# A change to a kernel

A Trainium2 kernel in raw Bass. Each change is traced through the code before it is run; then its result is given, and at the end why.

## The inputs

From the reference program:

~~~python
kernel_name = 'mk_gnn_preln_d4_gnn_r16_9cd523'
~~~

The reference program's inputs, by name, type and shape:

~~~text
x: float32 [625, 512]
src: int32 [20000]
dst: int32 [20000]
edge_weight: float32 [20000]
node_vec1: float32 [625, 1]
L0_gnn_W_conv: float32 [512, 128]
L0_gnn_b_conv: float32 [128]
L0_gnn_W_lin: float32 [128, 512]
L0_gnn_b_lin: float32 [512]
L1_gnn_W_l: float32 [512, 512]
L1_gnn_W_r: float32 [512, 512]
L1_gnn_b: float32 [512]
L2_gnn_f_w1: float32 [64, 16]
L2_gnn_f_b1: float32 [16]
L2_gnn_f_w2: float32 [16, 16]
L2_gnn_f_b2: float32 [16]
L2_gnn_s1_w: float32 [4, 16, 512]
L2_gnn_s1_b: float32 [4, 512]
L2_gnn_b1_w: float32 [4, 16, 512]
L2_gnn_b1_b: float32 [4, 512]
L2_gnn_wq: float32 [4, 512, 512]
L2_gnn_bq: float32 [4, 512]
L2_gnn_wk: float32 [4, 512, 512]
L2_gnn_bk: float32 [4, 512]
L2_gnn_wv: float32 [4, 512, 512]
L2_gnn_bv: float32 [4, 512]
L2_gnn_wo: float32 [4, 512, 512]
L2_gnn_bo: float32 [4, 512]
L2_gnn_s2_w: float32 [4, 16, 512]
L2_gnn_s2_b: float32 [4, 512]
L2_gnn_b2_w: float32 [4, 16, 512]
L2_gnn_b2_b: float32 [4, 512]
L2_gnn_m_w1: float32 [4, 512, 512]
L2_gnn_m_b1: float32 [4, 512]
L2_gnn_m_w2: float32 [4, 512, 512]
L2_gnn_m_b2: float32 [4, 512]
L3_gnn_W_f: float32 [512, 4, 64]
L3_gnn_att_src_f: float32 [4, 64]
L3_gnn_att_dst_f: float32 [4, 64]
L3_gnn_bias_f: float32 [256]
L3_gnn_W_b: float32 [512, 4, 64]
L3_gnn_att_src_b: float32 [4, 64]
L3_gnn_att_dst_b: float32 [4, 64]
L3_gnn_bias_b: float32 [256]
L3_gnn_W_fuse: float32 [512, 512]
L3_gnn_b_fuse: float32 [512]
L3_gnn_bn_gamma: float32 [512]
L3_gnn_bn_beta: float32 [512]
~~~

## The kernel

This version passes the check below. Parts that the changes do not touch are left out, as marked.

~~~python
from collections import namedtuple
from contextlib import ExitStack
import numpy as np
import concourse.bass as bass
from concourse import mybir
F32 = mybir.dt.float32
F32R = mybir.dt.float32r
BF16 = mybir.dt.bfloat16
F16 = mybir.dt.float16
I32 = mybir.dt.int32
ALU = mybir.AluOpType
ACT = mybir.ActivationFunctionType
AX = mybir.AxisListType
P = 128
N = 625
NT = (N + P - 1) // P
NP = NT * P
TAIL = N - (NT - 1) * P
HALF = NP // 2
D = 512
KT = D // P
# ... lines 22 to 33 left out
HEADS = 4
DH = D // HEADS
L3H = 4
L3C = D // (2 * L3H)
# ... lines 38 to 42 left out
RING = 6
STAGE = 4
OUTER = 2
# ... lines 46 to 48 left out
PRE_BIG = ["src", "w", "base", "dst"] + [f"l0_{t}" for t in range(NT)] + ["z1", "cond", "hall"]
MID_BIG = ["degw", "agg"] + [f"l1_{t}" for t in range(NT)] + ["degc"]
# ... lines 51 to 54 left out
def attention_order(scores_first):
    steps = []
    for k in range(HEADS * NT + LAG):
        scores = [("S", k)] if k < HEADS * NT else []
        kk = k - LAG
        turned = [("T", kk)] if kk >= 0 else []
        for what, behind in (("PVa", PVA_AT), ("PVb", PVB_AT)):
            if kk >= behind and (kk - behind) % NT == 0:
                turned.insert(-1, (what, (kk - behind) // NT))
        steps += scores + turned if scores_first else turned + scores
    return steps + [("PVb", HEADS - 1)]
ATT = attention_order(True)
ATT_ACT = attention_order(False)
BLOCK_BIG = (FIRST_NORM + [f"q{h}" for h in range(HEADS)] + [f"k{h}" for h in range(HEADS)]
# ... lines 69 to 71 left out
PAIR = [TURN[2 * p] // 2 for p in range(NJ // 2)]
# ... lines 73 to 77 left out
PRE_ROW = ["vec", "brow"] + [f"o{t}" for t in range(NT)]
MID_ROW = [f"z{t}" for t in range(NT)] + sum([[f"r{t}", f"a{t}"] for t in range(NT)], [])
# ... lines 80 to 84 left out
assert PRE_BIG.index("hall") == len(PRE_BIG) - 1 and PRE_BIG.index("hall") % NBIG == 2
# ... lines 86 to 88 left out
BIG0 = {n: i for i, n in enumerate(PRE_BIG + MID_BIG)}
BIGB = len(BIG0)
BIGBLK = {n: BIGB + i for i, n in enumerate(BLOCK_BIG)}
BIG3 = {n: BIGB + BLOCKS * len(BLOCK_BIG) + i for i, n in enumerate(L3_BIG)}
ROW0 = {n: i for i, n in enumerate(PRE_ROW + MID_ROW)}
ROWB = len(ROW0)
# ... lines 95 to 101 stand in the diff
VECS = 3 * BLOCKS * KT + 4 * KT + 1
RING_L3 = RING_BLK + BLOCKS * PERBLK
S_COND = 2 + 2 * KT
S_BLK = S_COND + 4
S_PERBLK = PERBLK + 4
S_L3 = S_BLK + BLOCKS * S_PERBLK - 4
assert PERBLK % RING == 0 and S_PERBLK % STAGE == 0 and S_COND % OUTER == 0 and S_L3 % OUTER == 0
WV, WQ, WK, WO, W1, W2 = (KT * i for i in range(6))
LN_L1, LN_IN, LN_BLK = NT, 2 * NT, 3 * NT
LN_FIRST = LN_IN + 1
# ... lines 112 to 118 stand in the diff
    ctx = ExitStack()
    with ctx:
        def sb(name, shape, dt):
            return ctx.enter_context(nc.sbuf_tensor(name, shape, dt))
        def sem(name):
            return ctx.enter_context(nc.semaphore(name))
        x = sb("x", [P, NT, D], F32)
        z = sb("z", [P, NT, D], F32)
        arena1 = sb("arena1", [P, 2 * 2 * HEADS * NP], F32R)
        arena2 = sb("arena2", [P, 2 * NT * D], F32R)
        arena3 = sb("arena3", [P, 2 * NT * NP], F32R)
        acc = sb("acc", [P, NT * NP + NT * NJ // 2 * 3 * L3C], F32)
        mask = sb("mask", [P, NT, NP], F32)
        ringw = sb("ringw", [P, RING, 2, D], F32R)
        raw = sb("raw", [P, OUTER, D], F32)
        condw = sb("condw", [P, 4, D], F32R)
        condT = sb("condT", [P, NP], F32R)
        bias = sb("bias", [P, 3, D], F32)
        xn = sb("xn", [P, 2, D], F32)
# ... lines 138 to 157 left out
        flag = sb("flag", [P, 4, NT], F32)
        nsmax = sb("nsmax", [P, HEADS * NT], F32)
        den = sb("den", [P, HEADS * NT], F32)
        rden = sb("rden", [P, HEADS * NT], F32)
# ... lines 162 to 180 left out
        yT = arena3[:, 0:2 * KT * NP].rearrange("p (s k n) -> p s k n", s=2, k=KT)
        pT = arena3[:, :].rearrange("p (s k n) -> p s k n", s=2, k=NT)
        staged = [raw[:, i, :] for i in range(OUTER)] + [xn[:, i, :] for i in range(STAGE - OUTER)] + [bias[:, i, :] for i in range(3)]
        qT = arena1[:, 0:2 * HEADS * NP].rearrange("p (s k n) -> p s k n", s=2, k=HEADS)
        kT = arena1[:, 2 * HEADS * NP:4 * HEADS * NP].rearrange("p (s k n) -> p s k n", s=2, k=HEADS)
        adj = arena1[:, 0:2 * NT * NP].rearrange("p (s k n) -> p s k n", s=2, k=NT)
        vrow = arena2[:, :].rearrange("p (s k n) -> p s k n", s=2, k=NT)
        h0 = arena1[:, 2 * NT * NP:2 * NT * NP + 2 * NT * P].rearrange("p (s k n) -> p s k n", s=2, k=NT)
        BC0 = 2 * NT * NP + 2 * NT * P
        bc_hl = arena1[:, BC0:BC0 + 2 * P].rearrange("p (s n) -> p s n", s=2)
        AT0 = 2 * 2 * HEADS * NP - 2 * NP
        aT = arena1[:, AT0:AT0 + 2 * NP].rearrange("p (s n) -> p s n", s=2)
        zrow = arena1[:, 0:2 * NT * D].rearrange("p (s k n) -> p s k n", s=2, k=NT)
        w_r = [arena1[:, 2 * NT * D + 2 * D * k:2 * NT * D + 2 * D * (k + 1)].rearrange("p (s n) -> p s n", s=2) for k in range(KT)]
        adjc = [[arena2[:, (4 * i + t) * NP:(4 * i + t + 1) * NP] for t in range(4)] + [arena3[:, (8 + i) * NP:(9 + i) * NP]]
                for i in range(2)]
        adjacc = acc[:, 0:NT * 2 * ACCW].rearrange("p (t c n) -> p t c n", t=NT, c=2)
        cnt_acc = adjacc[:, :, 0, 0:NP]
        w_acc = adjacc[:, :, 1, 0:NP]
        hot_src = [m[:, :, :].rearrange("p t n -> p (t n)").bitcast(BF16)[:, b * CH * NP:(b + 1) * CH * NP].rearrange(
            "p (j n) -> p j n", j=CH) for m in (mask, z) for b in range(2)]
        hot_abs = [mask[:, NT - 1, :].bitcast(BF16)[:, b * NP:(b + 1) * NP] for b in range(2)]
        tmp64 = [mask[0:2 * NF, i, :] for i in range(NT)]
        pbuf = acc[:, 0:4 * NP].rearrange("p (b n) -> p b n", b=4)
        rbuf = acc[:, 4 * NP:6 * NP].rearrange("p (b n) -> p b n", b=2)
        ybuf = acc[:, 6 * NP:6 * NP + 2 * D].rearrange("p (b n) -> p b n", b=2)
        vbuf = acc[:, 6 * NP + 2 * D:6 * NP + 4 * D].rearrange("p (b n) -> p b n", b=2)
        t1 = w_acc[:, 0:2, 0:D]
        t2 = hot_dst[:, :, :, :].rearrange("p b j n -> p (b j n)").bitcast(F32)[:, 0:2 * D].rearrange("p (b n) -> p b n", b=2)
        maskT = acc[:, 0:NT * NP].rearrange("p (t n) -> p t n", t=NT)
        spare32 = hot_dst[:, :, :, :].rearrange("p b j n -> p (b j n)").bitcast(F32)
        wraw = spare32[:, 0:D].rearrange("p (k n) -> p k n", k=2)
        att = spare32[:, D:2 * D].rearrange("p (i n) -> p i n", i=2)
        wsum = spare32[:, 2 * D:2 * D + KT * 2 * NJ].rearrange("p (k i j) -> p k i j", k=KT, i=2)
        wprod = acc[:, 6 * NP + 4 * D:6 * NP + 6 * D].rearrange("p (i k n) -> p i k n", i=2, k=2)
# ... lines 216 to 221 left out
        scr = [arena1[:, i * NP:(i + 1) * NP] for i in range(2)]
# ... lines 223 to 230 left out
        combT = yT
# ... lines 232 to 238 left out
        psum = ctx.enter_context(nc.psum_tensor("psum", [P, 2 * NBIG + NROW, D], F32))
# ... lines 240 to 256 left out
        def brow(u):
            return row[u % NROW][:, :]
        big_full = sem("big_full")
        big_read = sem("big_read")
        row_full = sem("row_full")
        row_read = sem("row_read")
        raw_ld = [sem(f"raw_ld{i}") for i in range(STAGE + 3)]
        split_done = sem("split_done")
# ... lines 265 to 294 left out
        whi_up = sem("whi_up")
        wlo_up = sem("wlo_up")
        chi_up = sem("chi_up")
        clo_up = sem("clo_up")
        dpow_up = sem("dpow_up")
        dinv_up = sem("dinv_up")
# ... lines 301 to 316 left out
        ln_up = sem("ln_up")
        clamp_up = sem("clamp_up")
        pen_up = sem("pen_up")
        mask_up = sem("mask_up")
# ... lines 321 to 330 left out
        shi_up = sem("shi_up")
# ... lines 332 to 379 left out
        sh_up = sem("sh_up")
        fn_up = sem("fn_up")
        y_full = sem("y_full")
        y_up = sem("y_up")
        stored = sem("stored")
# ... lines 385 to 392 stand in the diff
            for b in range(BLOCKS - 1):
                dmas |= {S_BLK + b * S_PERBLK + PERBLK + i: 6 for i in range(4)}
            return sum(16 * dmas.get(i, 1) for i in range(n + 1) if slot(i) == slot(n))
        LD_PERBLK = ld_count(S_BLK + S_PERBLK) - ld_count(S_BLK)
        PV_COLS = {"PVa": slice(0, ROW_SPLIT[0]), "PVb": slice(ROW_SPLIT[0], NP)}
        def ringpart(m):
            return ringw[:, m % RING, 0, :], ringw[:, m % RING, 1, :]
# ... lines 400 to 426 left out
        def mask_of(st, j):
            return mask[:, st, :] if j < L3H else maskT[:, st, :]
        def pool_l3(g, rstd_of, rest):
            def item(i):
                if i < 2:
                    n = S_L3 + i
                    at = slice(2 * i, 2 * i + 2)
                    g.wait_ge(shi_up, n + 1)
                    g.tensor_tensor(wb[:, 1, at, 0:L3H * L3C], staged[slot(n)].rearrange("p (k c) -> p k c", k=2),
                                    wb[:, 0, at, 0:L3H * L3C].bitcast(F32), ALU.subtract).then_inc(split_done, 1)
                else:
                    rest(S_L3 + i, ringpart(RING_L3 + i - 2))
# ... lines 439 to 472 left out
        def act_l3(act, high, turned_relu):
# ... lines 474 to 502 left out
            def second_branch(i):
                act.wait_ge(misc_full, MISC[f"vb{i}"] + 1)
                if i == 0:
                    act.wait_ge(split_done, S_L3 + 5)
# ... lines 507 to 534 left out
            def last_high(h):
                k, at = PAIR[3], slice(h * HALF, (h + 1) * HALF)
                act.wait_ge(combd_up, h + 2)
                act.activation(combT[:, 0, k, at], comb[:, k, at], ACT.Identity, bias=l3col[:, 0, k:k + 1]).then_inc(comb_hi_up, 1)
# ... lines 539 to 560 left out
            for n in range(NJ * NT):
                i, st = divmod(n, NT)
                j = TURN[i]
                if n in DVE_ADDS:
                    act.wait_ge(emd_up, DVE_ADDS.index(n) + 1)
                else:
                    act.wait_ge(em_up, n + 1 - sum(d < n for d in DVE_ADDS))
# ... lines 568 to 593 left out
        def pe_l3(pe, turn_norm):
            w = L3H * L3C
            def hidden_and_own(t):
# ... lines 597 to 601 left out
                if t == 0:
                    pe.wait_ge(split_done, S_L3 + 2)
                    pe.wait_ge(watt_up, 4 * BLOCKS + 2)
                pe.wait_ge(big_read, BIG3[f"l3_{t}"] + 1)
                row_mm(pe, brow(u)[:, 0:wide_w],
                       sum([parts(tile_of(yT, k, t), [wb[:, s, k, :] for s in range(2)]) for k in range(KT)], [])).then_inc(h_full, 1)
            def hidden(t):
                u = ROW3[f"Hf{t}"]
                pe.wait_ge(h_read, NT + t - NROW + 1)
                pe.wait_ge(split_done, S_L3 + 4)
                def weight(k):
                    return [r[:, (k % 2) * w:(k % 2 + 1) * w] for r in ringpart(RING_L3 + k // 2)]
                row_mm(pe, brow(u)[:, 0:w], sum([parts(tile_of(yT, k, t), weight(k)) for k in range(KT)], [])).then_inc(h_full, 1)
# ... lines 615 to 652 left out
            def fuse(o, pairs):
                ks = [PAIR[p] for p in pairs]
                pe.wait_ge(split_done, S_L3 + KT + o + 1)
# ... lines 656 to 748 left out
        def dve_l3(dve, step, relu_rest, l3_norm):
            f32 = lambda ap: ap.bitcast(F32)
            def own(t):
                u = ROW3[f"Hb{t}"]
                dve.wait_ge(h_full, t + 1)
                dve.tensor_copy(l3s[:, 0:2, t, :], brow(u)[:, L3H * L3C:wide_w].rearrange("p (i j) -> p i j", i=2)).then_inc(acol_up, 1)
# ... lines 755 to 798 left out
            def branches(n):
# ... lines 800 to 807 left out
                if n == 2:
                    dve.wait_ge(split_done, S_L3 + 2 * KT)
# ... lines 810 to 826 left out
            def last_rest(h):
                k, at = PAIR[3], slice(h * HALF, (h + 1) * HALF)
# ... lines 829 to 885 left out
            def result(ts, at, y):
                dve.tensor_tensor(x[:, ts, at], x[:, ts, at], y, ALU.add).then_inc(y_up, 1)
# ... lines 888 to 891 left out
            at = slice(0, 2 * P)
# ... lines 893 to 897 left out
            for o, y in ((2, y2), (3, y3)):
                at = slice(o * P, (o + 1) * P)
# ... lines 900 to 952 left out
        def _(sp):
# ... lines 954 to 966 left out
            def stage(n, src, it=0):
                if n >= S_L3:
                    if 2 <= n - S_L3 < 5:
                        sp.wait_ge(xb_up, NT + BLOCKS * 2 * NT)
                    else:
# ... lines 972 to 981 stand in the diff
                    to = to.rearrange("p (k c) -> p k c", k=src.shape[1])
                sp.dma_start(to, src).then_inc(raw_ld[slot(n)], 16)
            def stage_cond(n, w, b, extra, it=0):
                before = n - (OUTER if slot(n) < OUTER else STAGE)
                sp.wait_ge(split_done, before + 1 + it * S_PERBLK)
                for i in range(4):
                    sp.dma_start(staged[slot(n)][32 * i:32 * i + C16, :], w).then_inc(raw_ld[slot(n)], 16)
                sp.dma_start(staged[slot(n)][C16:P:32, :], b.unsqueeze(0).broadcast_to([4, D])).then_inc(raw_ld[slot(n)], 16)
                c = extra.shape[1]
                sp.dma_start(staged[slot(n)][C16 + 1:P:32, :].rearrange("p (k c) -> p k c", c=c),
                             extra[0:4, :].unsqueeze(1).broadcast_to([4, D // c, c])).then_inc(raw_ld[slot(n)], 16)
# ... lines 993 to 999 left out
            stage(Q_CONV, columns(a["L0_gnn_W_conv"], 0))
            stage(Q_LIN, a["L0_gnn_W_lin"])
# ... lines 1002 to 1005 left out
            for b in ("L3_gnn_bias_f", "L3_gnn_bias_b", "L3_gnn_b_fuse", "L3_gnn_bn_gamma", "L3_gnn_bn_beta", "L0_gnn_b_conv"):
                v = a[b].rearrange("(k p) -> k p", p=P)
                sp.dma_start(vec[v0:v0 + v.shape[0], :], v).then_inc(vec_ld, 16)
                v0 += v.shape[0]
            assert v0 == VECS
# ... lines 1011 to 1023 stand in the diff
                        if it:
                            sp.wait_ge(watt_up, 4 * it)
                        else:
                            sp.wait_ge(l1p_up, NT)
                            sp.wait_ge(x_up, NT)
# ... lines 1029 to 1033 left out
                    for i in range(KT):
                        src = columns(by_col[q][it], i) if q in by_col else by_row[q][it][i * P:(i + 1) * P, :]
                        stage(S_BLK + q + i, src, it)
            for i, w in enumerate((a["L3_gnn_W_b"], a["L3_gnn_W_f"])):
                for j in range(2):
                    stage(S_L3 + 2 * i + j, w[2 * j * P:2 * (j + 1) * P].rearrange("(k p) h c -> p k (h c)", p=P))
            for i in range(KT):
                stage(S_L3 + KT + i, columns(a["L3_gnn_W_fuse"], i))
            finish(sp)
        def pool_l2(g, rstd_of, rest, rest_cond):
            for it in range(BLOCKS):
                def rests(q, first, last):
                    for i in range(first, last):
                        rest(S_BLK + q + i, ringpart(RING_BLK + q + i), it)
# ... lines 1048 to 1066 left out
                for k in range(HEADS * NT):
                    wait_apart(g, rden_up, it * HEADS * NT + k + 1)
                    g.tensor_scalar(pbuf[:, k % 4, :], pbuf[:, k % 4, :], rden[:, k:k + 1], flag[:, 1, k % NT:k % NT + 1],
# ... lines 1070 to 1078 left out
                for i in range(4 if it < BLOCKS - 1 else 0):
                    tile = LN_BLK + (it + 1) * 2 * NT + i
                    rest_cond(S_BLK + PERBLK + i, i, it, behind=tile - 2 if i >= 2 else None)
# ... lines 1082 to 1084 left out
        def _(g):
# ... lines 1086 to 1119 left out
            def rest(n, to, it=0):
                g.wait_ge(shi_up, n + 1 + it * S_PERBLK)
                g.tensor_tensor(to[1], staged[slot(n)], to[0].bitcast(F32), ALU.subtract).then_inc(split_done, 1)
            def rest_cond(n, kind, it=0, behind=None):
                if behind is None:
                    g.wait_ge(split_done, n + it * S_PERBLK)
                else:
                    g.wait_ge(rstd_up, behind + 1)
                r = staged[slot(n)]
                to = condw[:, kind, :]
                g.wait_ge(shi_up, n + 1 + it * S_PERBLK)
                lo = slice(P // 2, P)
                g.tensor_tensor(to[lo, :], r[lo, :], to[lo, :].bitcast(F32), ALU.subtract).then_inc(split_done, 1)
                g.wait_ge(split_done, n + 1 + it * S_PERBLK)
            for t in range(NT):
                rstd_of(t, t)
            for m in range(2):
                rest(m, ringpart(m))
            for t in range(NT):
                g.wait_ge(xn_up, t + 1)
                g.wait_ge(row_read, ROW0["brow"] + 1)
# ... lines 1141 to 1143 left out
            with g.Fori(0, passes + 1) as kp:
                with g.Fori(0, NG // HOT) as gi:
                    for b in range(HOT):
                        gr = gi * HOT + b
                        c = kp * NG + gr + 1
                        hot = hot_dst[:, b, :, 0:WIN]
                        g.wait_ge(hot_dst_up, c)
                        for i in range(3):
                            ins = g.tensor_tensor(
# ... lines 1153 to 1174 stand in the diff
                rstd_of(LN_FIRST + 2 * t, NT + t)
            pool_l2(g, rstd_of, rest, rest_cond)
            pool_l3(g, rstd_of, rest)
        def act_turned(act, ln, t, b):
            u = BIGBLK[f"t{ln}_{t}"]
            act.wait_ge(big_full, u + b * len(BLOCK_BIG) + 1)
            act.activation(yT[:, 0, :, t * P:(t + 1) * P], bflat(u)[:, 0:D].rearrange("p (k n) -> p k n", k=KT),
# ... lines 1182 to 1185 left out
        def act_l2(act, high):
            def turned(ln, t, b):
                act_turned(act, ln, t, b)
            for it in range(BLOCKS):
                nb, nr = it * len(BLOCK_BIG), it * len(BLOCK_ROW)
                def highs(q, first, last):
                    for i in range(first, last):
                        high(S_BLK + q + i, ringpart(RING_BLK + q + i)[0], it)
# ... lines 1194 to 1196 left out
                if it:
                    act.wait_ge(row_full, ROWB + nr)
# ... lines 1199 to 1213 left out
                for i, to in enumerate((qT, kT)):
                    for h in range(HEADS):
# ... lines 1216 to 1219 left out
                        n = i * HEADS + h + 2
                        highs((WK, WO, W1)[n // KT], n % KT, n % KT + 1)
                for what, k in ATT_ACT:
# ... lines 1223 to 1226 left out
                    elif what == "T":
# ... lines 1228 to 1231 left out
                    else:
                        u, at = BIGBLK[f"{what}{k}"], PV_COLS[what]
                        act.wait_ge(big_full, u + nb + 1)
                        act.activation(qT[:, 0, k, at], big[u % NBIG][:, 0, 0:at.stop - at.start], ACT.Copy).then_inc(ohi_up, 1)
                for t in range(NT):
                    turned(1, t, it)
                    if t == 2:
                        act.wait_ge(row_full, ROWBLK["wo4"] + nr + 1)
# ... lines 1240 to 1242 left out
                if it == BLOCKS - 1:
                    act.wait_ge(big_read, BIGBLK[f"S{HEADS * NT - 1}"] + nb + 1)
                    for t in range(NT):
                        act.activation(mask[:, t, :], mask[:, t, :], ACT.Identity, bias=flag[:, 3, t:t + 1], scale=DH ** -0.5).then_inc(m3_up, 1)
                for o in range(KT):
# ... lines 1248 to 1251 left out
                    for i in ((), (), (0,), (1, 2, 3))[o] if it < BLOCKS - 1 else ():
                        high(S_BLK + PERBLK + i, condw[:, i, :], it)
                if it < BLOCKS - 1:
                    for i in range(2):
                        high(S_BLK + S_PERBLK + i, ringpart(RING_BLK + i)[0], it)
                    turned(0, 0, it + 1)
        @block.scalar
        def _(act):
            def high(n, to, it=0):
                act.wait_ge(raw_ld[slot(n)], ld_count(n) + it * LD_PERBLK)
                act.activation(to, staged[slot(n)], ACT.Copy).then_inc(shi_up, 1)
# ... lines 1263 to 1269 left out
            for m in range(2):
                high(m, ringpart(m)[0])
            act.wait_ge(emb_up, 1)
            act.activation(tmp64[4], tmp64[3], ACT.Sin).then_inc(sin_done, 1)
            def turned_relu(u, i, t):
                act.wait_ge(big_full, u + 1)
                act.activation(yT[:, 0, :, t * P:(t + 1) * P], bflat(u)[:, 0:D].rearrange("p (k n) -> p k n", k=KT),
                               ACT.Relu).then_inc(yhi_up, 1)
            for t in range(NT):
                turned_relu(BIG0[f"l0_{t}"], t, t)
            act.wait_ge(big_read, BIG0["z1"] + 1)
            act.activation(mask[0:C16, 2, :], mask[0:C16, 1, :], ACT.Sigmoid).then_inc(sig_done, 1)
            act.activation(ones_r[:, :], ones[:, :], ACT.Copy).then_inc(sig_done, 1)
            for m in range(2, 4):
                high(m, ringpart(m)[0])
# ... lines 1285 to 1292 left out
                        act.activation(hot_abs[b % 2], iota16[:, :], ACT.Abs, bias=src_col[:, CH - 1, bass.ds(g, 1)], scale=-1.0).then_inc(hot_abs_up, 1)
                        act.wait_ge(hot_abs_up, kp * NG + g + 1)
                        act.activation(hot_src[b][:, CH - 1, :], hot_abs[b % 2], ACT.Relu, bias=1.0, scale=-1.0).then_inc(hot_act_up, 1)
            act.wait_ge(acc_up, 3)
            for t in range(NT):
# ... lines 1298 to 1305 stand in the diff
                    act.wait_ge(h0lo_up, t - 1)
                act.activation(h0[:, 0, t, :], own_part(BIG0["hall"], t), ACT.Copy, scale=degs[:, 3, t:t + 1]).then_inc(h0hi_up, 1)
            u = BIG0["agg"]
# ... lines 1309 to 1329 stand in the diff
            def entry(t):
# ... lines 1331 to 1341 stand in the diff
                    act_turned(act, 0, t - 2, 0)
                entry(t)
                for i in (2 * t - 4, 2 * t - 3) if t in (2, 3) else ():
                    high(S_BLK + WV + i, ringpart(RING_BLK + WV + i)[0])
            act_l2(act, high)
            act_l3(act, high, turned_relu)
# ... lines 1348 to 1353 left out
        def row_mm(pe, to, terms):
            for i, (l, r) in enumerate(terms):
                ins = pe.matmul(to, l, r, start=(i == 0), stop=(i == len(terms) - 1))
            return ins
        def parts(l, r):
            return [(l[0], r[0]), (l[0], r[1]), (l[1], r[0])]
        def free_big(pe, u, it=0):
            if u >= NBIG:
                pe.wait_ge(big_read, u - NBIG + 1 + it)
        def free_row(pe, u, it=0):
# ... lines 1364 to 1369 left out
        def wcol(m, k):
            return [w[:, k * P:(k + 1) * P] for w in ringpart(m)]
        def tile_of(t2, k, t):
            return [t2[:, s, k, t * P:(t + 1) * P] for s in range(2)]
        def both(t2, k):
            return [t2[:, s, k, :] for s in range(2)]
        def pe_cond(pe, ln, t, b):
            u = BIGBLK[f"c{ln}_{t}"]
            free_big(pe, u, b * len(BLOCK_BIG))
            if t == 0:
                pe.wait_ge(split_done, S_COND + 2 * ln + 2 + b * S_PERBLK)
            for i in range(2):
                ins = pe.matmul(big[u % NBIG][:, i, :], condT[:, t * P:(t + 1) * P], condw[:, 2 * ln + i, :], start=True, stop=True)
# ... lines 1383 to 1388 left out
        def pe_l2(pe, turn_norm):
# ... lines 1390 to 1393 left out
            for it in range(BLOCKS):
                nb, nr, ns = it * len(BLOCK_BIG), it * len(BLOCK_ROW), it * S_PERBLK
                def values(t):
# ... lines 1397 to 1399 left out
                    if t == 0:
                        pe.wait_ge(split_done, S_BLK + WV + KT + ns)
                    row_mm(pe, brow(u)[:, :], sum([parts(tile_of(yT, k, t), ringpart(RING_BLK + WV + k)) for k in range(KT)], [])).then_inc(
# ... lines 1403 to 1414 left out
                for i in range(2):
                    for h in range(HEADS):
# ... lines 1417 to 1419 left out
                        pe.wait_ge(split_done, S_BLK + q + 1 + ns)
                        wide_mm(pe, u, sum([parts(wcol(RING_BLK + q, k), both(yT, k)) for k in range(KT)], [])).then_inc(big_full, 1)
                def row_terms(name, t, left, w, pieces):
                    pe.wait_ge(split_done, S_BLK + w + pieces[-1] + 1 + ns)
# ... lines 1424 to 1431 left out
                def out_end(t):
                    pe.wait_ge(big_read, BIGBLK["PVa3" if t < 3 else "PVb3"] + nb + 1)
                    row_terms("wo", t, qT, WO, range(KT - 1, KT)).then_inc(row_full, 1)
                def hidden_end(t):
                    pe.wait_ge(hlo_up, (it + 1) * KT)
                    row_terms("m2_", t, kT, W2, range(KT - 1, KT)).then_inc(row_full, 1)
                for what, k in ATT:
# ... lines 1439 to 1445 left out
                    if what == "S":
                        h, t = k // NT, k % NT
                        pe.wait_ge(big_read, BIGBLK[f"k{h}"] + nb + 1)
                        wide_mm(pe, u, parts(tile_of(qT, h, t), both(kT, h))).then_inc(big_full, 1)
                    elif what == "T":
                        pe.wait_ge(pn_up, it * HEADS * NT + k + 1)
                        turn(pe, u, pbuf[:, k % 4, :], NT).then_inc(big_full, 1)
                    else:
                        at = PV_COLS[what]
# ... lines 1455 to 1468 left out
                for o in range(KT):
                    u = BIGBLK[f"m{o}"]
                    free_big(pe, u, nb)
                    pe.wait_ge(split_done, S_BLK + W1 + o + 1 + ns)
# ... lines 1473 to 1494 left out
        def _(pe):
# ... lines 1496 to 1518 left out
            pe.transpose(brow(u)[:, 0:VECS], vec[:, :], ident[0:VECS, 0:VECS]).then_inc(row_full, 1)
# ... lines 1520 to 1529 left out
            pe.wait_ge(split_done, Q_LIN + 1)
            row_mm(pe, brow(u)[:, :], parts([bc_hl[:, 0, :], bc_hl[:, 1, :]], ringpart(Q_LIN))).then_inc(row_full, 1)
# ... lines 1532 to 1534 left out
            wide_mm(pe, u, [(f_w2[:, :], mask[0:C16, 3, :])]).then_inc(big_full, 1)
            u = BIG0["hall"]
            free_big(pe, u)
            pe.wait_ge(split_done, Q_CONV + 1)
            pe.wait_ge(big_read, BIG0[f"l0_{NT - 1}"] + 1)
            for t in range(NT):
                ins = row_mm(pe, own_part(u, t), sum([parts(tile_of(yT, k, t), wcol(Q_CONV, k)) for k in range(KT)], []))
            ins.then_inc(big_full, 1)
            pe.wait_ge(big_read, BIG0["hall"])
# ... lines 1544 to 1564 left out
            def column_sums(name, ready, tile_parts):
                u = BIG0[name]
                free_big(pe, u)
                for st in range(NT):
                    pe.wait_ge(ready, st + 1)
                    for i, m in enumerate(tile_parts(st)):
                        for to, at in zip(dsum(u), (slice(0, 3 * P), slice(3 * P, NP))):
                            ins = pe.matmul(to, ones_r[:, :], m[:, at], start=(st == 0 and i == 0), stop=(st == NT - 1 and i == 1))
# ... lines 1573 to 1575 left out
            u = BIG0["agg"]
            free_big(pe, u)
            for st in range(NT):
                pe.wait_ge(h0lo_up, st + 1)
                for i, (l, r) in enumerate(parts(both(h0, st), both(adj, st))):
# ... lines 1581 to 1584 left out
            def out_rows(t):
                u = ROW0[f"o{t}"]
                free_row(pe, u)
                if t < 2:
                    pe.wait_ge(acc_up, 5)
                else:
                    pe.wait_ge(big_read, BIG0["agg"] + 1)
                row_mm(pe, brow(u)[:, :], parts([aT[:, s, t * P:(t + 1) * P] for s in range(2)], ringpart(Q_LIN))).then_inc(row_full, 1)
# ... lines 1593 to 1601 stand in the diff
                row_mm(pe, brow(u)[:, :], sum([parts(tile_of(yT, k, t), [w_r[k][:, s, :] for s in range(2)]) for k in range(KT)], [])).then_inc(row_full, 1)
            def mean(t):
                u = ROW0[f"a{t}"]
                free_row(pe, u)
                row_mm(pe, brow(u)[:, :], sum([parts([adjc[s][st][:, t * P:(t + 1) * P] for s in range(2)], both(zrow, st)) for st in range(NT)], [])).then_inc(row_full, 1)
            for t in range(3):
                out_rows(t)
            turn_norm(BIG0["l1_0"], LN_L1, 0)
            out_rows(3)
            turn_norm(BIG0["l1_1"], LN_L1 + 1, 1)
            out_rows(4)
            for t in range(2, NT):
                turn_norm(BIG0[f"l1_{t}"], LN_L1 + t, t)
                left(t - 2)
# ... lines 1616 to 1622 stand in the diff
                if t == 0:
                    pe.wait_ge(row_read, ROW0["z4"] + 1)
                mean(t)
                if t == 1:
                    pe_cond(pe, 0, 0, 0)
# ... lines 1628 to 1635 left out
        def dve_first(dve, f32):
            def norm_tile(ln, t, b):
                return (LN_BLK + b * 2 * NT + ln * NT + t if b or ln else LN_FIRST + 2 * t), (NT + ln * NT + t) % (2 * NT)
# ... lines 1639 to 1654 left out
            def turned_rest(ln, t, b):
                u = BIGBLK[f"t{ln}_{t}"]
                dve.wait_ge(yhi_up, 2 * NT + b * 2 * NT + ln * NT + t + 1)
                dve.tensor_tensor(yT[:, 1, :, t * P:(t + 1) * P], bflat(u)[:, 0:D].rearrange("p (k n) -> p k n", k=KT),
                                  f32(yT[:, 0, :, t * P:(t + 1) * P]), ALU.subtract).then_inc(big_read, 1)
            return First(norm_tile, centred, scaled, turned_rest)
        def dve_l2(dve, tile_sums, tile_moments, tile_stats, entry_stats, f32, relu_rest, l3_norm):
            dve.wait_ge(mask_up, NT)
            norm_tile, centred, scaled, turned_rest = dve_first(dve, f32)
            for it in range(BLOCKS):
                nb, nr = it * len(BLOCK_BIG), it * len(BLOCK_ROW)
                def residual(name, t, xb):
                    u = ROWBLK[f"{name}{t}"]
                    dve.wait_ge(row_full, u + nr + 1)
                    dve.wait_ge(xb_up, xb)
                    dve.tensor_tensor(z[:, t, :], brow(u)[:, :], z[:, t, :], ALU.add).then_inc(row_read, 1)
# ... lines 1671 to 1677 left out
                def values(t):
                    u = ROWBLK[f"v{t}"]
                    dve.wait_ge(bias_ld, 48 * it + 48)
                    dve.wait_ge(row_full, u + nr + 1)
                    if t >= 2:
                        dve.wait_ge(vlo_up, it * NT + t - 1)
                    dve.tensor_tensor(vbuf[:, t % 2, :], brow(u), bias[:, 0, :], ALU.add).then_inc(
# ... lines 1685 to 1707 left out
                for i, to in enumerate((qT, kT)):
                    for h in range(HEADS):
                        u = BIGBLK["qk"[i] + str(h)]
                        dve.wait_ge(qkhi_up, it * 2 * HEADS + i * HEADS + h + 1)
# ... lines 1712 to 1714 left out
                for what, k in ATT + [("last", 0)]:
# ... lines 1716 to 1732 left out
                    elif what in PV_COLS:
# ... lines 1734 to 1736 left out
                        u, at = BIGBLK[f"{what}{k}"], PV_COLS[what]
                        dve.wait_ge(ohi_up, it * 2 * HEADS + 2 * k + 1 + (what == "PVb"))
                        dve.tensor_tensor(qT[:, 1, k, at], big[u % NBIG][:, 0, 0:at.stop - at.start], f32(qT[:, 0, k, at]), ALU.subtract).then_inc(big_read, 1)
# ... lines 1740 to 1781 left out
                if it == BLOCKS - 1:
# ... lines 1783 to 1785 left out
                    dve.wait_ge(row_full, ROWBLK["wo4"] + nr + 1)
# ... lines 1787 to 1790 left out
                    for t in range(NT):
                        u = ROWBLK[f"m2_{t}"]
                        dve.wait_ge(row_full, u + nr + 1)
                        dve.wait_ge(xz_up, t + 1)
                        dve.tensor_tensor(x[:, t, :], brow(u)[:, :], z[:, t, :], ALU.add).then_inc(row_read, 1)
                        dve.wait_ge(row_read, u + nr + 1)
                        tile_stats(LN_L3 + t, NT + t, x[:, t, :])
                        if t == 0:
                            dve.wait_ge(split_done, S_L3)
# ... lines 1800 to 1815 left out
        def _(dve):
# ... lines 1817 to 1835 left out
            for name, to in (("src", src_col), ("w", w_col)):
                dve.wait_ge(big_full, BIG0[name] + 1)
                dve.tensor_copy(to[:, :, :], bflat(BIG0[name])[:, 0:CH * NG].rearrange("p (j g) -> p j g", j=CH)).then_inc(big_read, 1)
# ... lines 1839 to 1870 left out
            def turned_rest(u, i, t):
                dve.wait_ge(yhi_up, i + 1)
                dve.scalar_tensor_tensor(yT[:, 1, :, t * P:(t + 1) * P], bflat(u)[:, 0:D].rearrange("p (k n) -> p k n", k=KT),
                                         0.0, f32(yT[:, 0, :, t * P:(t + 1) * P]), ALU.max, ALU.subtract).then_inc(big_read, 1)
# ... lines 1875 to 1902 left out
            dve.wait_ge(row_full, u + 1)
            dve.tensor_copy(cols[:, :], brow(u)[:, 0:VECS]).then_inc(row_read, 1)
# ... lines 1905 to 1912 left out
            dve.tensor_tensor(mask[0:C16, 3, :], z1, mask[0:C16, 2, :], ALU.mult).then_inc(silu_up, 1)
            u = ROW0["brow"]
            dve.wait_ge(col_ld, 16 * 2)
            dve.wait_ge(row_full, u + 1)
            dve.tensor_tensor(bias[:, 0, :], brow(u)[:, :], bias[:, 0, :], ALU.add).then_inc(row_read, 1)
# ... lines 1918 to 1968 left out
            def own_sums(name, to, done):
                u = BIG0[name]
# ... lines 1971 to 1976 left out
            def count_rest(t):
                dve.wait_ge(chi_up, t + 1)
                dve.tensor_tensor(adjc[1][t], cnt_acc[:, t, :], f32(adjc[0][t]), ALU.subtract).then_inc(clo_up, 1)
# ... lines 1980 to 1984 left out
            dve.scalar_tensor_tensor(degs[:, 3, :], degs[:, 0, :], 0.0, degs[:, 2, :], ALU.is_gt, ALU.mult).then_inc(dinv_up, 1)
            dve.wait_ge(dinv_up, 1)
            u = BIG0["hall"]
# ... lines 1988 to 1994 left out
            dve.tensor_scalar(mask[:, 0, :], cnt_acc[:, 0, :], 1.0, None, ALU.max).then_inc(big_read, 2)
            for t in range(1, NT):
                dve.tensor_scalar(mask[:, t, :], cnt_acc[:, t, :], 1.0, None, ALU.max).then_inc(clamp_up, 1 + (t == 1))
            dve.wait_ge(chi_up, NT)
            step(dve.tensor_scalar(flag[:, 1, :], flag[:, 0, :], 0.5, None, ALU.is_gt))
            step(dve.tensor_scalar(flag[:, 2, :], flag[:, 1, :], NOEDGE, None, ALU.mult))
            step(dve.tensor_scalar(flag[:, 3, :], flag[:, 2, :], -1.0, NOEDGE, ALU.mult, ALU.add))
            u = BIG0["agg"]
            for h in range(2):
                at = slice(h * HALF, (h + 1) * HALF)
                dve.wait_ge(ahi_up, h + 1)
                dve.tensor_tensor(aT[:, 1, at], big[u % NBIG][:, h, 0:HALF], f32(aT[:, 0, at]), ALU.subtract).then_inc((acc_up, big_read)[h], 1)
            def left_rest(t):
                u = ROW0[f"z{t}"]
                dve.wait_ge(zhi_up, t + 1)
                dve.tensor_tensor(zrow[:, 1, t, :], brow(u)[:, :], f32(zrow[:, 0, t, :]), ALU.subtract).then_inc(row_read, 1)
            for t in range(NT + 2):
                if t < NT:
                    u = ROW0[f"o{t}"]
                    dve.wait_ge(row_full, u + 1)
                    dve.wait_ge(xb_up, t + 1)
                    dve.scalar_tensor_tensor(x[:, t, :], brow(u)[:, :], degs[:, 3, t:t + 1], x[:, t, :], ALU.mult, ALU.add).then_inc(row_read, 1)
                    dve.wait_ge(row_read, u + 1)
                    tile_stats(LN_L1 + t, NT + t, x[:, t, :])
                if 1 <= t <= NT:
                    if t >= 3:
                        dve.wait_ge(big_full, BIG0[f"l1_{t - 3}"] + 1)
# ... lines 2022 to 2046 stand in the diff
                if t >= 2:
                    dve.wait_ge(x_up, t - 1)
                dve.tensor_tensor(t1[:, t % 2, :], brow(u)[:, :], bias[:, 1, :], ALU.add).then_inc(row_read, 1)
            def with_mean(t):
                u = ROW0[f"a{t}"]
                dve.wait_ge(row_full, u + 1)
                dve.wait_ge(row_read, ROW0[f"r{t}"] + 1)
                if t == 0:
                    dve.wait_ge(w_up, 3)
                if t >= 2:
                    dve.wait_ge(l1p_up, t - 1)
                dve.scalar_tensor_tensor(t2[:, t % 2, :], brow(u)[:, :], rcnt[:, 1, t:t + 1], t1[:, t % 2, :],
                                         ALU.mult, ALU.add).then_inc(row_read, 1)
# ... lines 2060 to 2065 left out
                tile_stats(LN_IN + 2 * t, t, x[:, t, :])
            def entry_stats(t):
                dve.wait_ge(z_up, t + 1)
                tile_stats(LN_FIRST + 2 * t, NT + t, z[:, t, :])
            first = dve_first(dve, f32)
# ... lines 2071 to 2095 stand in the diff
                normalise(LN_L3 + t, NT + t, x[:, t, :], xn[:, t % 2, :])
            dve_l2(dve, tile_sums, tile_moments, tile_stats, entry_stats, f32, turned_rest, l3_norm)
            dve_l3(dve, step, turned_rest, l3_norm)
NAMES = (
    ["x", "src", "dst", "edge_weight", "node_vec1"]
# ... lines 2101 to 2107 left out
def kernel(**inputs):
# ... lines 2109 to 2118 left out
    out = nc.dram_tensor("out_x", (N, D), F32, kind="ExternalOutput").ap()
# ... lines 2120 to 2122 left out
~~~

## The check

Each version is built for the chip and then run in the instruction-level simulator with its race detector on. The run must end, and the outputs must be finite and agree with the reference within bounds. A version can fail by a data race, a semaphore race, a deadlock, NaN or inf, wrong values, a read of memory that it has not written, or a refusal by the build. The simulator fills memory that was never written with NaN and refuses most reads of bytes that still belong to an earlier tile.

## Change 1, to the kernel above

~~~diff
--- before.py
+++ after.py
@@ -95,7 +95,9 @@
 ROWBLK = {n: ROWB + i for i, n in enumerate(BLOCK_ROW)}
 HROW = {n: i for i, n in enumerate(L3_ROW)}
 ROW3 = {n: ROWB + BLOCKS * len(BLOCK_ROW) + i for i, n in enumerate(L3_ROW)}
-Q_CONV, Q_LIN, Q_L, Q_R = 0, 1, 2, 2 + KT
+Q_CONV, Q_LIN = 0, 1
+Q_LEFT, Q_RIGHT = (2, 3, 6, 7), (4, 5, 8, 9)
+RING_LEFT = 2
 RING_BLK = 2 + KT
 PERBLK = 6 * KT
 F_LOADS = 3 + 2 * 4
@@ -112,7 +114,6 @@
 LN_L3 = LN_BLK + BLOCKS * 2 * NT
 XN_L3 = LN_IN
 First = namedtuple("First", "norm_tile centred scaled turned_rest")
-MASK_ORDER = [3, 4, 0, 1, 2]
 def wide(ap640):
     return ap640.rearrange("p (h n) -> p h n", h=2)
 def build(nc, a, out):
@@ -385,8 +386,8 @@
         def slot(n):
             if n >= S_L3:
                 return (0, 1, STAGE, STAGE + 1, STAGE + 2, 0, 1, 2)[n - S_L3]
-            if n in (Q_R, Q_R + 1):
-                return STAGE + 2 * (n - Q_R)
+            if n in Q_RIGHT[:2]:
+                return STAGE + 2 * Q_RIGHT.index(n)
             return (n - S_COND) % STAGE if n >= S_COND else n % OUTER
         def ld_count(n):
             dmas = {S_COND + i: 6 for i in range(4)}
@@ -972,10 +973,10 @@
                         sp.wait_ge(split_done, n + 1 - (4 if n < S_L3 + 2 else 5))
                     if n == S_L3 + 7:
                         sp.wait_ge(big_full, BIG3[f"l3_{NT - 1}"] + 1)
-                elif n == Q_R:
+                elif n in Q_RIGHT[:2]:
                     sp.wait_ge(xb_up, NT)
-                elif n >= OUTER and n != Q_R + 1:
-                    before = n - (STAGE if S_COND <= n else OUTER)
+                elif n >= OUTER:
+                    before = n - (STAGE if S_COND <= n or n in Q_LEFT[2:] else OUTER)
                     sp.wait_ge(split_done, before + 1 + it * S_PERBLK)
                 to = staged[slot(n)]
                 if len(src.shape) == 3:
@@ -1011,13 +1012,14 @@
             sp.dma_start(bias[:, 0, :], a["L0_gnn_b_lin"].partition_broadcast(P)).then_inc(col_ld, 16)
             sp.dma_start(bias[:, 1, :], a["L1_gnn_b"].partition_broadcast(P)).then_inc(col_ld, 16)
             for k in range(0, KT, 2):
-                for q, w in ((Q_L, a["L1_gnn_W_l"]), (Q_R, a["L1_gnn_W_r"])):
+                for q, w in ((Q_LEFT, a["L1_gnn_W_l"]), (Q_RIGHT, a["L1_gnn_W_r"])):
                     for i in (k, k + 1):
-                        stage(q + i, w[i * P:(i + 1) * P, :])
+                        stage(q[i], w[i * P:(i + 1) * P, :])
             sp.wait_ge(const0, 3)
-            sp.wait_ge(big_full, BIG0[f"l1_{NT - 1}"] + 1)
             for it in range(BLOCKS):
                 for i, (w, b, extra) in enumerate(conds):
+                    if it == 0 and i == OUTER:
+                        sp.wait_ge(big_full, BIG0[f"l1_{NT - 1}"] + 1)
                     stage_cond(S_COND + i, w[it], b[it], extra, it)
                 for q in (WV, WQ, WK, WO, W1, W2):
                     if q == WK:
@@ -1153,22 +1155,30 @@
                                 hot_dst[:, b, :, (i + 1) * WIN:(i + 2) * WIN], hot,
                                 w_part[:, i, :, bass.ds(gr, 1)].broadcast_to([P, CH, WIN]), ALU.mult)
                         ins.then_inc(hot_w_up, 1)
+            def left_rest(k):
+                rest(Q_LEFT[k], ringpart(RING_LEFT + k))
+            def right_rest(k):
+                rest(Q_RIGHT[k], [w_r[k][:, i, :] for i in range(2)])
+            for k in range(2):
+                left_rest(k)
             g.wait_ge(w_up, 1)
             g.tensor_tensor(degs[:, 2, :], degs[:, 1, :], half[:, :], ALU.pow).then_inc(dpow_up, 1)
-            for m in range(2, RING):
-                rest(m, ringpart(m))
+            g.wait_ge(dinv_up, 1)
+            for k in range(2):
+                right_rest(k)
+            for k in range(2, KT):
+                left_rest(k)
             for t in range(NT):
                 rstd_of(LN_L1 + t, NT + t)
-                if t != 2:
-                    k = t - (t > 2)
-                    rest(Q_R + k, [w_r[k][:, i, :] for i in range(2)])
+            for k in range(2, KT):
+                right_rest(k)
+            for i in range(4):
+                rest_cond(S_COND + i, i)
             def moved_mean(t):
                 rstd_of(LN_IN + 2 * t, t)
                 g.wait_ge(rstd_up, LN_IN + 2 * t + 1)
                 g.tensor_scalar(nmr[:, t:t + 1], mv[:, t, 0:1], rstd[:, t:t + 1], -1.0, ALU.mult, ALU.mult).then_inc(nmr_up, 1)
             for t in range(NT):
-                for i in (2 * t, 2 * t + 1) if t < 2 else ():
-                    rest_cond(S_COND + i, i, behind=LN_FIRST if i == 2 else None)
                 moved_mean(t)
                 for i in (2 * t - 4, 2 * t - 3) if t in (2, 3) else ():
                     rest(S_BLK + WV + i, ringpart(RING_BLK + WV + i))
@@ -1298,8 +1308,10 @@
                 act.activation(adj[:, 0, t, :], w_acc[:, t, :], ACT.Copy).then_inc(whi_up, 1)
             for t in range(NT):
                 act.activation(adjc[0][t], cnt_acc[:, t, :], ACT.Copy, accum_out=flag[:, 0, t:t + 1]).then_inc(chi_up, 1)
-            for m in range(4, RING):
-                high(m, ringpart(m)[0])
+            for k in range(2):
+                high(Q_RIGHT[k], w_r[k][:, 0, :])
+            for k in range(2, KT):
+                high(Q_LEFT[k], ringpart(RING_LEFT + k)[0])
             act.wait_ge(dinv_up, 1)
             for t in range(NT):
                 if t >= 2:
@@ -1309,21 +1321,22 @@
             act.wait_ge(big_full, u + 1)
             for h in range(2):
                 act.activation(aT[:, 0, h * HALF:(h + 1) * HALF], big[u % NBIG][:, h, 0:HALF], ACT.Copy).then_inc(ahi_up, 1)
-            for k in range(2):
-                high(Q_R + k, w_r[k][:, 0, :])
-            for t in range(NT):
-                turned_relu(BIG0[f"l1_{t}"], NT + t, t)
-                if t == 2:
-                    high(Q_R + 2, w_r[2][:, 0, :])
-                if t == 4:
-                    act.wait_ge(row_full, ROW0["o4"] + 1)
-                    high(Q_R + 3, w_r[3][:, 0, :])
-            for t in range(NT):
+            act.wait_ge(clamp_up, NT)
+            for t in range(NT):
+                act.activation(mask[:, t, :], mask[:, t, :], ACT.Ln).then_inc(ln_up, 1)
+            def left_high(t):
                 act.wait_ge(row_full, ROW0[f"z{t}"] + 1)
                 act.activation(zrow[:, 0, t, :], brow(ROW0[f"z{t}"]), ACT.Copy).then_inc(zhi_up, 1)
-            act.wait_ge(clamp_up, NT)
-            for t in MASK_ORDER:
-                act.activation(mask[:, t, :], mask[:, t, :], ACT.Ln).then_inc(ln_up, 1)
+            for t in range(NT):
+                turned_relu(BIG0[f"l1_{t}"], NT + t, t)
+                if t in (1, 2):
+                    high(Q_RIGHT[t + 1], w_r[t + 1][:, 0, :])
+                if t >= 3:
+                    left_high(t - 3)
+            for t in range(2, NT):
+                left_high(t)
+                for i in (2 * t - 4, 2 * t - 3) if t < 4 else ():
+                    high(S_COND + i, condw[:, i, :])
             def gate(t):
                 act.wait_ge(row_read, ROW0[f"a{t}"] + 1)
                 act.activation(t1[:, t % 2, :], t2[:, t % 2, :], ACT.Sigmoid).then_inc(gate_up, 1)
@@ -1331,11 +1344,9 @@
                 act.wait_ge(nmr_up, t + 1)
                 act.activation(z[:, t, :], x[:, t, :], ACT.Relu, bias=nmr[:, t:t + 1], scale=rstd[:, t:t + 1]).then_inc(z_up, 1)
             for t in range(NT):
-                for i in (2 * t, 2 * t + 1) if t < 2 else ():
-                    high(S_COND + i, condw[:, i, :])
                 if t == NT - 1:
                     act.wait_ge(row_read, ROW0["r4"] + 1)
-                    act.wait_ge(split_done, Q_R + KT)
+                    act.wait_ge(split_done, Q_RIGHT[1] + 1)
                     act_bias(act, 0)
                 gate(t)
                 if t in (2, 3):
@@ -1593,9 +1604,9 @@
             def left(t):
                 u = ROW0[f"z{t}"]
                 free_row(pe, u)
-                pe.wait_ge(split_done, Q_L + KT)
+                pe.wait_ge(split_done, Q_LEFT[-1] + 1)
                 pe.wait_ge(big_read, BIG0[f"l1_{t}"] + 1)
-                row_mm(pe, brow(u)[:, :], sum([parts(tile_of(yT, k, t), ringpart(Q_L + k)) for k in range(KT)], [])).then_inc(row_full, 1)
+                row_mm(pe, brow(u)[:, :], sum([parts(tile_of(yT, k, t), ringpart(RING_LEFT + k)) for k in range(KT)], [])).then_inc(row_full, 1)
             def right(t):
                 u = ROW0[f"r{t}"]
                 free_row(pe, u)
@@ -1616,7 +1627,7 @@
             column_sums("degc", clo_up, lambda st: [adjc[i][st] for i in range(2)])
             for t in range(3, NT):
                 left(t)
-            pe.wait_ge(split_done, Q_R + KT)
+            pe.wait_ge(split_done, Q_RIGHT[-1] + 1)
             pe.wait_ge(condT_up, 2)
             for t in range(NT):
                 right(t)
@@ -2022,25 +2033,28 @@
                     normalise(LN_L1 + t - 1, NT + t - 1, x[:, t - 1, :], xn[:, (t - 1) % 2, :])
                 if t >= 2:
                     turned_rest(BIG0[f"l1_{t - 2}"], NT + t - 2, t - 2)
-                if t == NT:
-                    left_rest(0)
-            for t in range(1, 3):
-                left_rest(t)
+                if t >= NT:
+                    left_rest(t - NT)
+            def attention_mask(t):
+                dve.wait_ge(clo_up, NT)
+                dve.tensor_scalar(cnt_acc[:, t, :], cnt_acc[:, t, :], 0.5, flag[:, 2, t:t + 1], ALU.is_lt, ALU.mult).then_inc(pen_up, 1)
+                dve.wait_ge(pen_up, t + 1)
+                dve.wait_ge(ln_up, t + 1)
+                dve.scalar_tensor_tensor(mask[:, t, :], mask[:, t, :], DH ** 0.5, cnt_acc[:, t, :], ALU.mult, ALU.add).then_inc(mask_up, 1)
+            attention_mask(0)
+            left_rest(2)
+            attention_mask(1)
             u = BIG0["degc"]
             own_sums("degc", rcnt[:, 0, :], big_read)
             dve.wait_ge(big_read, u + 1)
             dve.tensor_scalar(rcnt[:, 0, :], rcnt[:, 0, :], 1.0, None, ALU.max).then_inc(w_up, 1)
             dve.wait_ge(w_up, 2)
             dve.reciprocal(rcnt[:, 1, :], rcnt[:, 0, :]).then_inc(w_up, 1)
-            for t in range(3, NT):
-                left_rest(t)
-            def attention_mask(i):
-                t = MASK_ORDER[i]
-                dve.wait_ge(clo_up, NT)
-                dve.tensor_scalar(cnt_acc[:, t, :], cnt_acc[:, t, :], 0.5, flag[:, 2, t:t + 1], ALU.is_lt, ALU.mult).then_inc(pen_up, 1)
-                dve.wait_ge(pen_up, i + 1)
-                dve.wait_ge(ln_up, i + 1)
-                dve.scalar_tensor_tensor(mask[:, t, :], mask[:, t, :], DH ** 0.5, cnt_acc[:, t, :], ALU.mult, ALU.add).then_inc(mask_up, 1)
+            attention_mask(2)
+            left_rest(3)
+            attention_mask(3)
+            left_rest(4)
+            attention_mask(4)
             def with_bias(t):
                 u = ROW0[f"r{t}"]
                 dve.wait_ge(row_full, u + 1)
@@ -2071,25 +2085,19 @@
             def conditioned(t):
                 first.centred(0, t, 0)
                 first.scaled(0, t, 0)
-            attention_mask(0)
-            attention_mask(1)
             for t in range(NT):
                 with_bias(t)
-                if t == 0:
-                    attention_mask(2)
-                else:
-                    entry_stats(t - 1)
-                with_mean(t)
+                if t == 4:
+                    first.turned_rest(0, 1, 0)
+                if t >= 2:
+                    conditioned(t - 2)
                 if t == 3:
                     first.turned_rest(0, 0, 0)
-                elif t >= 1:
-                    conditioned(t - 1)
+                with_mean(t)
+                if t >= 1:
+                    entry_stats(t - 1)
                 gated(t)
-                if t == 3:
-                    first.turned_rest(0, 1, 0)
-                    conditioned(2)
-                if t < 2:
-                    attention_mask(3 + t)
+            conditioned(3)
             def l3_norm(t):
                 if t >= 2:
                     dve.wait_ge(big_full, BIG3[f"l3_{t - 2}"] + 1)
~~~

### Trace

1. Hunks in order.
 - Index constants: Q_LEFT = (2,3,6,7), Q_RIGHT = (4,5,8,9), RING_LEFT = 2; MASK_ORDER goes.
 - `slot`: n = 4 and 5 go to stages 4 and 6 (`bias` rows 0 and 2).
 - SP `stage`: n = 4, 5 wait on `xb_up`; n = 6, 7 use `n - STAGE`. The `l1_4` wait moves to cond 2.
 - Pool: left and right rests are reordered. Right 0 and 1 move up behind `dinv_up`, and the cond rests follow all right rests.
 - Scalar: right highs 0 and 1 move ahead of the `h0` loop; Ln, left highs and cond highs move.
 - PE: `left` and `right` take new split counts.
 - DVE: `left_rest`, `attention_mask` and the entry loop are reordered.

2. Are the counts of `shi_up` and `split_done` still in n order? Scalar high order is 0,1,2,3, then Q_RIGHT 0,1 = 4,5, Q_LEFT 2,3 = 6,7, Q_RIGHT 2,3 = 8,9 (inside the `turned_relu` loop at t = 1, 2), then cond 10..13. Pool order is 0,1; 2,3; 4,5; 6,7; 8,9; 10..13. SP stages k=0: 2,3,4,5; k=2: 6,7,8,9. All three agree, so `g.wait_ge(shi_up, n + 1)` names the right high each time.

3. Are staging slots reused too soon? Slot 0 holds n = 2, 6, 8, 10. n = 6 waits `split_done` ≥ 6-4+1 = 3, which is rest 2. n = 8 is not in Q_LEFT[2:], so before = 6 and it waits for 7, which is rest 6. n = 10: before = 8, waits for 9. n = 12 uses slot 2 (`xn` 0), and SP has by then passed `big_full` of `l1_4`, so the last transpose has read `xn`. `ld_count` sums over `slot(i)`, so it follows the new map. These close by count.

4. Ring parts: `ringpart(RING_LEFT + k)` gives ring slots 2..5, and `left` reads the same parts. It waits for `Q_LEFT[-1] + 1` = 8, which is rest 7. `right` waits for 10. `act_bias` waits for 6, after rest 5, the last reader of the stages in `bias` 0 and 2. All consistent.

5. What bytes of `arena1` do the moved right highs touch? With NT = 5, D = 512, NP = 640, HEADS = 4, `arena1` has 10240 elements per partition.
 - `adj`: 0 to 2·5·640 = 6400; its low half s=1 is 3200 to 6400, so tile 3 is 5120..5760 and tile 4 is 5760..6400.
 - `h0`: 6400 to 7680; s=0 is 6400..7040, s=1 is 7040..7680.
 - `w_r[k]`: 5120 + 1024k. `w_r[0]` high 5120..5632, low 5632..6144; `w_r[1]` high 6144..6656, low 6656..7168.
 So `w_r[0]` lies on `adj` low tiles 3 and 4, and `w_r[1]` lies on `adj` low tile 4 and on `h0`. The definition of `w_r` is printed and the diff leaves it as it is.

6. When are `adj` and `h0` still live? PE's "agg" loop does `pe.wait_ge(h0lo_up, st + 1)` and then `parts(both(h0, st), both(adj, st))`, which reads `adj` low tiles 3 and 4 and all of `h0`. Before the change the right highs came after `act.wait_ge(big_full, u + 1)` for agg, so those reads were complete. The removed position took that wait with it.

7. Scalar side after the change. `high(Q_RIGHT[0], w_r[0][:, 0, :])` and `high(Q_RIGHT[1], ...)` come after the `chi_up` loop and before `act.wait_ge(dinv_up, 1)` and the `h0` activations. They wait only on `raw_ld[4]` and `raw_ld[6]`, whose loads wait on `xb_up`. The lines that raise `xb_up` are left out. If `xb_up` comes early, these writes replace `adj` low values at 5120..5632 and 6144..6400 before agg reads them, since the `h0` loop follows on the same queue and PE waits for `h0`. If `xb_up` depended on agg, Scalar would block instead. Neither reading keeps `adj` intact. The "degw" sums also use `adj`; their call line is left out.

8. Pool side. Does `g.wait_ge(dinv_up, 1)` order the low writes? Once `dinv_up` is 1, Pool runs `right_rest(0)`, writing 5632..6144, and `right_rest(1)`, reading 6144..6656 and writing 6656..7168. `dinv_up` is raised by DVE before `hall` is scaled, and Scalar waits on the same `dinv_up` to start writing `h0`. So Scalar's `h0` tiles 0 and 1 of s=0 (6400..6656) are written while Pool may be reading them as `w_r[1]` high, and tiles 2 to 4 of s=0 (6656..7040) are written while Pool writes `w_r[1]` low there. No semaphore runs between these two streams. The Trainium skill states that the engines are independent processors ordered only by semaphores, and that unsynchronised access to the same memory is a hazard.

9. A second pair: Pool's write of 5632..6144 against PE's agg reads of `adj` low tiles 3 and 4. PE's waits are on `h0lo_up`; Pool's are on `shi_up` and `dinv_up`. Nothing printed orders the write after the read or before it. DVE's `h0` low write at 7040..7168 also meets Pool's `w_r[1]` low. `dinv_up` covers the degree sums but not the aggregation.

10. Remaining places. `w_r[2]` (7168..8192) and `w_r[3]` (8192..9216, meeting `aT` from 8960) stay at t = 1, 2 of the `turned_relu` loop. The high of `w_r[2]` comes after `aT` and thus after agg. For `w_r[3]`, the high at t = 2 follows `turned_relu` of l1_2, whose PE transpose is issued after `out_rows(4)`; so `aT` is read by then, as TensorE matmuls complete in program order. Both close.

11. DVE masks: `attention_mask(0)` waits for `ln_up` 1. Ln now comes before the `l1` highs and waits for `clamp_up` 5 = 2+1+1+1, raised before `aT` low. No cycle shows. Left highs 0 and 1 run at t = 3, 4, the rest at 2..4, each once and in order; `left_rest` follows the same order.

12. Weighing: the counts are sound, but the early right weights occupy bytes of `adj` and `h0` that are still in use. The unordered Pool and Scalar accesses at 6400..7040, and the Pool write against PE's read of `adj`, exist on any schedule that reaches them. Corrupted sums would follow too, but the detector should report the conflict first. The forecast is a data race, with wrong values or a stall as lesser possibilities.

Verdict before the run: it fails with a data race (chance of passing: 4 in 100).

### Result

The version failed with a data race.

~~~text
RaceCondition: Single-core race (core 0)
WRITE(arena1) without proper synchronization with prior op WRITE(arena1) which is Activation instruction #114, but this WRITE is only synchronized with Activation instructions through #107.
Prior Instruction I-1778 : ACT Activation wait:S[raw_ld4]>=16 out=[dt.float32r@arena1_set+5120:[[10240, 128], [1, 512]]] in=[dt.float32@bias_set:[[1536, 128], [1, 512]], 0, 1, 0] func=ActivationFunctionType.Copy  update:S[shi_up]++1
Current Instruction I-9167 : DVE TensorTensor wait:S[whi_up]>=4 out=[dt.float32r@arena1_set+5120:[[10240, 128], [1, 640]]] in=[dt.float32@acc_set+4760:[[7040, 128], [1, 640]], dt.float32@arena1_set+1920:[[10240, 128], [1, 640]]] op=AluOpType.subtract  update:S[wlo_up]++1
~~~

## Trying a fix

Steps 5 to 7 found it. I-1778, the Scalar high of `w_r[0]` at `arena1` 5120, is instruction #114; I-9167, DVE's `adj` low write of tile 3, is ordered only through #107. The highs need the agg `big_full` wait again, and shared counts carry left 2 and 3 along.

~~~diff
--- before.py
+++ after.py
@@ -1309,8 +1309,4 @@
             for t in range(NT):
                 act.activation(adjc[0][t], cnt_acc[:, t, :], ACT.Copy, accum_out=flag[:, 0, t:t + 1]).then_inc(chi_up, 1)
-            for k in range(2):
-                high(Q_RIGHT[k], w_r[k][:, 0, :])
-            for k in range(2, KT):
-                high(Q_LEFT[k], ringpart(RING_LEFT + k)[0])
             act.wait_ge(dinv_up, 1)
             for t in range(NT):
@@ -1322,4 +1318,8 @@
             for h in range(2):
                 act.activation(aT[:, 0, h * HALF:(h + 1) * HALF], big[u % NBIG][:, h, 0:HALF], ACT.Copy).then_inc(ahi_up, 1)
+            for k in range(2):
+                high(Q_RIGHT[k], w_r[k][:, 0, :])
+            for k in range(2, KT):
+                high(Q_LEFT[k], ringpart(RING_LEFT + k)[0])
             act.wait_ge(clamp_up, NT)
             for t in range(NT):
~~~

Scalar now writes `w_r[0]` and `w_r[1]` after agg has read `adj` and `h0`; Pool's low writes follow through `shi_up` 5 and 6. The order 4, 5, 6, 7 stays, so all counts hold. Pool waits longer before the `LN_L1` statistics, but the printed agg path needs nothing from Pool after `dpow_up`, so no cycle shows. The risk left is a hidden race in the reordered mask, staging or entry work, whose helpers are partly left out. Chance of passing: 77 in 100.

The patched version passed the check.

The run confirms that the version with the four highs behind agg's `big_full` passes; it was not run on a chip. The patch cures the fault, and Pool's low writes follow through `shi_up`. It gives up the early right highs. The highs of left 2 and 3, which write `ringw`, now also wait for agg, later than before the change, only to keep the count order. Pool's `g.wait_ge(dinv_up, 1)` is left without a use.

## Why change 1 failed

The rule is from the Trainium skill's big-picture page: engines are ordered only by semaphores, so a write to bytes shared by two views needs a semaphore path from every earlier use by another engine. Before the change, agg's `big_full` gave that path: its matmuls wait for `h0lo_up` and follow the "degw" sums, so the low half of `adj` had been written and read before any right high. The call for the "degw" sums and DVE's lines that write the low half are left out, so that part rests on the message and on the passing run. By the rule a chip could lose weights or `adj` values (not run).

The trace in hindsight. The forecast of the trace was right. Steps 5 and 6 decided it: the overlap of `w_r[0]` with `adj` low and the lost agg wait. The reported pair, two writes by Scalar and DVE, was not named; the trace paired the overlap with agg's reads and with Pool.

Step 7 is false in "Neither reading keeps `adj` intact": had Scalar blocked, it would have written nothing and `adj` would have stayed whole. Had Scalar written early, DVE's low write could still have come later, as in the reported pair; `adj` would then be whole there and the weights lost. That step also rested on the left-out lines that raise `xb_up`; the report shows the early Scalar write as a prior operation. Two smaller statements are false too. Step 1 gives `right` a new split count, but `Q_R + KT` and `Q_RIGHT[-1] + 1` are both 10; of these two waits, the one in `left` changes, from 6 to 8. Step 10 says the highs of `w_r[2]` and `w_r[3]` "stay" at t = 1, 2, but the removed lines had them at t = 2 and 4, the second behind the wait for `o4`; its reason why the new places are safe holds.

The second fault, Pool's and Scalar's accesses at 6400..7040 in step 8, follows from the printed code but is not in the message. The patched version lacks it: Scalar writes `h0` before the right highs on its own queue, and Pool's rests wait for those highs through `shi_up`. The same wait puts Pool's write of step 9 after agg's reads.

To carry over. When a write to a shared arena moves ahead of a wait, compute the destination's range in the arena and list every writer and reader of the aliased views that the dropped wait had covered, the earlier writers included.
